# Attention prologue: the first normalisation split over two engines, the first Q rotation moved from GpSimd to the Vector engine, and the first Q moved SBUF to SBUF with a semaphore per head

A Trainium2 kernel in raw Bass, reviewed for correctness before it was run.

## The reference

~~~python
import numpy as np
import jax
import jax.numpy as jnp
def _softmax(x, axis=-1):
    return jax.nn.softmax(x, axis=axis)
def _gelu(x):
    return jax.nn.gelu(x, approximate=True)
def _silu(x):
    return jax.nn.silu(x)
def _sigmoid(x):
    return jax.nn.sigmoid(x)
def _layernorm(x, axis=-1, eps=1e-05):
    m = jnp.mean(x, axis=axis, keepdims=True)
    v = jnp.var(x, axis=axis, keepdims=True)
    return (x - m) / jnp.sqrt(v + eps)
def _scatter_add(tgt, idx, src, axis=0):
    return tgt.at[idx].add(src)
def _segment_sum(src, seg, n):
    return jax.ops.segment_sum(src, seg, n)
kernel_name = 'mk_early_fusion_d1_tok_img1024_r4_a8685e'
def setup_inputs(seed: int=0):
    np.random.seed(seed)
    _w = jnp.asarray
    def _rec_inputs():
        import jax
        import jax.numpy as jnp
        _rk = jax.random.key(seed)
        x = -0.00150118 + 0.499729 * jax.random.normal(jax.random.fold_in(_rk, 1), (8, 256, 64, 2), jnp.float32)
        txt = 0.00326275 + 2.8086 * jax.random.normal(jax.random.fold_in(_rk, 2), (8, 512, 256), jnp.float32)
        return (x, txt)
    x, txt = _rec_inputs()
    def _L0_tok_setup():
        import jax, jax.numpy as jnp
        import numpy as np
        import math
        H = 256
        N = 64
        CH = 1
        SEQ_L = 256
        key = jax.random.key(seed)
        k1, k2, k3, k4 = jax.random.split(key, 4)
        log_dt = jax.random.uniform(k1, (H,), dtype=jnp.float32, minval=math.log(0.001), maxval=math.log(0.1))
        inv_A_real = jnp.log(0.5 * jnp.ones((H, N), jnp.float32)) + 0.1 * jax.random.normal(k2, (H, N), dtype=jnp.float32)
        A_imag = jnp.broadcast_to(math.pi * jnp.arange(N, dtype=jnp.float32), (H, N)).copy()
        B_ri = jax.random.normal(k3, (H, N, 2), dtype=jnp.float32) * 0.5
        C_ri = jax.random.normal(k4, (CH, H, N, 2), dtype=jnp.float32) * 0.5
        return {'log_dt': log_dt, 'inv_A_real': inv_A_real, 'A_imag': A_imag, 'B_ri': B_ri, 'C_ri': C_ri, 'L': SEQ_L}
    _L0_tok_all = _L0_tok_setup()
    _L0_tok_in = {k: v for k, v in _L0_tok_all.items() if k in ('log_dt', 'inv_A_real', 'A_imag', 'B_ri')}
    del _L0_tok_all
    def _L0_attn_setup():
        import jax, jax.numpy as jnp
        import numpy as np
        H, KV, DH = (16, 4, 64)
        def _rotate_half(t):
            t1, t2 = (t[..., :DH // 2], t[..., DH // 2:])
            return jnp.concatenate([-t2, t1], axis=-1)
        key = jax.random.key(seed)
        k1, k2, k3, k4, k5 = jax.random.split(key, 5)
        B, L, D = (1, 1024, 256)
        s = 0.02
        return {'x': jax.random.normal(k1, (B, L, D), dtype=jnp.float32), 'Wq': jax.random.normal(k2, (D, H * DH), dtype=jnp.float32) * s, 'Wk': jax.random.normal(k3, (D, KV * DH), dtype=jnp.float32) * s, 'Wv': jax.random.normal(k4, (D, KV * DH), dtype=jnp.float32) * s, 'Wo': jax.random.normal(k5, (H * DH, D), dtype=jnp.float32) * s}
    _L0_attn_all = _L0_attn_setup()
    _L0_attn_in = {k: v for k, v in _L0_attn_all.items() if k in ('Wq', 'Wk', 'Wv', 'Wo')}
    del _L0_attn_all
    def _L0_ffn_setup():
        import jax, jax.numpy as jnp
        import numpy as np
        HIDDEN = 256
        NUM_EXPERTS = 8
        TOP_K = 2
        B, S = (4, 256)
        key = jax.random.key(seed)
        ks = jax.random.split(key, 8)
        H, E = (HIDDEN, NUM_EXPERTS)
        sc = lambda fan_in: 1.0 / np.sqrt(fan_in)
        x = jax.random.normal(ks[0], (B, S, H), dtype=jnp.float32)
        Wr = jax.random.uniform(ks[1], (H, E), minval=-sc(H), maxval=sc(H), dtype=jnp.float32)
        br = jax.random.uniform(ks[2], (E,), minval=-sc(H), maxval=sc(H), dtype=jnp.float32)
        W1 = jax.random.uniform(ks[3], (E, H, 2 * H), minval=-sc(H), maxval=sc(H), dtype=jnp.float32)
        b1 = jax.random.uniform(ks[4], (E, 2 * H), minval=-sc(H), maxval=sc(H), dtype=jnp.float32)
        W2 = jax.random.uniform(ks[5], (E, 2 * H, H), minval=-sc(2 * H), maxval=sc(2 * H), dtype=jnp.float32)
        b2 = jax.random.uniform(ks[6], (E, H), minval=-sc(2 * H), maxval=sc(2 * H), dtype=jnp.float32)
        return {'x': x, 'Wr': Wr, 'br': br, 'W1': W1, 'b1': b1, 'W2': W2, 'b2': b2}
    _L0_ffn_all = _L0_ffn_setup()
    _L0_ffn_in = {k: v for k, v in _L0_ffn_all.items() if k in ('Wr', 'br', 'W1', 'b1', 'W2', 'b2')}
    del _L0_ffn_all
    return {'x': x, 'txt': txt, 'L0_tok_log_dt': _L0_tok_in['log_dt'], 'L0_tok_inv_A_real': _L0_tok_in['inv_A_real'], 'L0_tok_A_imag': _L0_tok_in['A_imag'], 'L0_tok_B_ri': _L0_tok_in['B_ri'], 'L0_attn_Wq': _L0_attn_in['Wq'], 'L0_attn_Wk': _L0_attn_in['Wk'], 'L0_attn_Wv': _L0_attn_in['Wv'], 'L0_attn_Wo': _L0_attn_in['Wo'], 'L0_ffn_Wr': _L0_ffn_in['Wr'], 'L0_ffn_br': _L0_ffn_in['br'], 'L0_ffn_W1': _L0_ffn_in['W1'], 'L0_ffn_b1': _L0_ffn_in['b1'], 'L0_ffn_W2': _L0_ffn_in['W2'], 'L0_ffn_b2': _L0_ffn_in['b2']}
def reference(x, txt, L0_tok_log_dt, L0_tok_inv_A_real, L0_tok_A_imag, L0_tok_B_ri, L0_attn_Wq, L0_attn_Wk, L0_attn_Wv, L0_attn_Wo, L0_ffn_Wr, L0_ffn_br, L0_ffn_W1, L0_ffn_b1, L0_ffn_W2, L0_ffn_b2):
    import jax
    import jax.numpy as jnp
    def _L0_tok_ref(log_dt, inv_A_real, A_imag, B_ri, C_ri, L):
        import jax, jax.numpy as jnp
        import numpy as np
        import math
        H = 256
        N = 64
        CH = 1
        SEQ_L = 256
        dt = jnp.exp(log_dt)
        A = -jnp.exp(inv_A_real) + 1j * A_imag
        B = B_ri[..., 0] + 1j * B_ri[..., 1]
        C = C_ri[..., 0] + 1j * C_ri[..., 1]
        dtA = A * dt[:, None]
        dA = (1.0 + dtA / 2) / (1.0 - dtA / 2)
        C_term = C * B[None]
        log_dA = jnp.log(dA)
        V = jnp.exp(log_dA[:, :, None] * jnp.arange(L))
        K = 2.0 * jnp.einsum('chn,hnl->chl', C_term, V).real
        return K.astype(jnp.float32)
    def _L0_attn_ref(x, Wq, Wk, Wv, Wo):
        import jax, jax.numpy as jnp
        import numpy as np
        H, KV, DH = (16, 4, 64)
        def _rotate_half(t):
            t1, t2 = (t[..., :DH // 2], t[..., DH // 2:])
            return jnp.concatenate([-t2, t1], axis=-1)
        B, L, D = x.shape
        G = H // KV
        q = (x @ Wq).reshape(B, L, H, DH)
        k = (x @ Wk).reshape(B, L, KV, DH)
        v = (x @ Wv).reshape(B, L, KV, DH)
        inv_freq = 1.0 / 10000.0 ** (jnp.arange(0, DH, 2, dtype=jnp.float32) / DH)
        t = jnp.arange(L, dtype=jnp.float32)
        freqs = t[:, None] * inv_freq[None, :]
        emb = jnp.concatenate([freqs, freqs], axis=-1)[None, :, None, :]
        cos, sin = (jnp.cos(emb), jnp.sin(emb))
        q = q * cos + _rotate_half(q) * sin
        k = k * cos + _rotate_half(k) * sin
        qg = q.reshape(B, L, KV, G, DH)
        scale = DH ** (-0.5)
        attn = jnp.einsum('bqkgd,bskd->bkgqs', qg, k) * scale
        attn = jax.nn.softmax(attn, axis=-1)
        out = jnp.einsum('bkgqs,bskd->bqkgd', attn, v).reshape(B, L, H * DH)
        return out @ Wo
    def _L0_ffn_ref(x, Wr, br, W1, b1, W2, b2):
        import jax, jax.numpy as jnp
        import numpy as np
        HIDDEN = 256
        NUM_EXPERTS = 8
        TOP_K = 2
        B, S = (4, 256)
        B_, S_, H = x.shape
        xf = x.reshape(-1, H)
        logits = xf @ Wr + br
        topk_w, topk_idx = jax.lax.top_k(logits, TOP_K)
        topk_w = jax.nn.softmax(topk_w, axis=-1)
        gate = jnp.sum(jax.nn.one_hot(topk_idx, NUM_EXPERTS, dtype=xf.dtype) * topk_w[..., None], axis=1)
        h = jax.nn.relu(jnp.einsum('th,ehf->etf', xf, W1) + b1[:, None, :])
        y = jnp.einsum('etf,efh->eth', h, W2) + b2[:, None, :]
        out = jnp.einsum('te,eth->th', gate, y)
        return out.reshape(B_, S_, H)
    h = _L0_tok_ref(L0_tok_log_dt, L0_tok_inv_A_real, L0_tok_A_imag, L0_tok_B_ri, x, 256)
    h = jnp.concatenate([h, txt], axis=1)
    h = h + _L0_attn_ref(_layernorm(h, axis=-1), L0_attn_Wq, L0_attn_Wk, L0_attn_Wv, L0_attn_Wo)
    h = h + _L0_ffn_ref(_layernorm(h, axis=-1), L0_ffn_Wr, L0_ffn_br, L0_ffn_W1, L0_ffn_b1, L0_ffn_W2, L0_ffn_b2)
    return h
_drawn_inputs = setup_inputs
def setup_inputs(seed=0):
    import zlib
    import numpy as np
    out = dict(_drawn_inputs(seed))
    spreads = {}
    factors = {'L0_tok_inv_A_real': 2.679,
     'L0_attn_Wq': 8.0,
     'L0_attn_Wk': 8.0,
     'L0_attn_Wv': 8.0,
     'L0_attn_Wo': 8.0,
     'L0_ffn_br': 27.488,
     'L0_ffn_b1': 58.103,
     'L0_ffn_b2': 30.701,
     'L0_ffn_Wr': 2.799,
     'L0_ffn_W1': 3.988,
     'L0_ffn_W2': 3.003}
    for name, (base, spread) in spreads.items():
        noise = np.random.default_rng([zlib.crc32(name.encode()), seed]).standard_normal(out[name].shape)
        drawn = base * np.exp(spread * noise) if base else spread * noise
        out[name] = jnp.asarray(drawn.astype(out[name].dtype))
    for name, factor in factors.items():
        out[name] = (out[name] * factor).astype(out[name].dtype)
    return out
~~~

## The kernel before

This version passed the check below.

Parts that the change does not touch are left out, as marked.

~~~python
import math
from contextlib import ExitStack
import numpy as np
import concourse.bass as bass
from concourse import mybir
P = 128
NB, SEQ, D = 8, 768, 256
IMG, TXT = 256, 512
NS = 64
HEADS, KV, DH = 16, 4, 64
GH = HEADS // KV
TT = SEQ // P
IT = IMG // P
KC = D // P
TOK = NB * SEQ
NE, FF, TOPK = 8, 512, 2
FC = FF // P
EPS = 1e-5
LOADED = (5 * KC + 2) * 16
NIT = NB * KV
STRIDE = TOK + P
SLOTS = NE * STRIDE
NT = TOK * TOPK // P + NE
DX = D + 8
# ... lines 25 to 28 left out
ALU = mybir.AluOpType
ACT = mybir.ActivationFunctionType
AX = mybir.AxisListType
# ... lines 32 to 43 left out
def vandermonde(nc, sem, io, ident, img_d, acc2_d, wq, wk, wv, wr, br, loaded):
    AN, BN = 4, 64
    GM = NB * AN
    HH = IMG // P
    SL = 16
    SQUARE = [8, 16, 32]
    LOG2E, MAGIC = 1.4426950408889634, 12582912.0
    LN2HI, LN2LO = 0.693359375, -2.12194440e-4
    with ExitStack() as ctx:
        def sb(name, shape, dt=F32):
            return ctx.enter_context(nc.sbuf_tensor(name, shape, dt))
# ... lines 55 to 74 left out
        ps = ctx.enter_context(nc.psum_tensor("ps_v", [P, 8, 512], F32))
# ... lines 76 to 83 left out
        with nc.Block() as block:
            @block.sync
            def _(sp):
# ... lines 87 to 92 left out
                for c in range(KC):
                    rows = slice(P * c, P * c + P)
                    sp.dma_start(wv[:, c], io["Wv"][rows]).then_inc(loaded, 16)
                    for h in range(2):
                        half = slice(DH // 2 * h, DH // 2 * (h + 1))
                        for w, name in ((wk, "Wk"), (wq, "Wq")):
                            sp.dma_start(w[:, c, h].rearrange("p (x d) -> p x d", d=DH // 2),
                                         io[name][rows].rearrange("p (x d) -> p x d", d=DH)[:, :, half]).then_inc(loaded, 16)
                sp.dma_start(wr[:], io["Wr"].rearrange("(k p) n -> p k n", p=P)).then_inc(loaded, 16)
                sp.dma_start(br[:], io["br"].unsqueeze(0).to_broadcast([P, NE])).then_inc(loaded, 16)
                out = img_d.rearrange("c (q j) (a b) -> j a c q b", j=4, a=AN)
                for hh in range(HH):
                    sp.wait_ge(bank_out, 4 * (hh + 1))
                    for j in range(4):
                        for a in range(AN):
                            row = AN * NB * j + NB * a
                            sp.dma_start(out[j, a][:, hh * 32:hh * 32 + 32, :], kt[row:row + NB, hh * 32:hh * 32 + 32, :]).then_inc(stored, 16)
                sp.wait_ge(stored, 16 * HH * 4 * AN)
                sp.wait_ge(loaded, LOADED)
            @block.gpsimd
# ... lines 113 to 168 left out
            def _(v):
# ... lines 170 to 199 left out
                mark(v.scalar_tensor_tensor(out=zim[:], in0=w, scalar=2.0, in1=rden, op0=ALU.mult, op1=ALU.mult))
                v.tensor_scalar(b2[:], bri[:], 2.0, None, ALU.mult).then_inc(nat_ready, 1)
                mark(v.memset(wre[:, :, 0], 1.0))
                mark(v.memset(wim[:, :, 0], 0.0))
# ... lines 204 to 239 left out
                for q in range(4):
# ... lines 241 to 249 left out
                    mark(v.tensor_tensor(gre[:, heads], t1, t2, ALU.add))
                    v.tensor_tensor(gim[:, heads], t4, t3, ALU.subtract).then_inc(g_ready, 1)
                    v.wait_ge(g_ready, q + 1)
def attention(nc, sem, io, ident, img_d, oT_d, wq, wk, wv, loaded):
    STEPS = GH * TT
    HALF = SEQ // 2
    QD = 32
    NQ, NJ = P // QD, SEQ // QD
    HALFSTEPS = STEPS // 2
    RING = 4
    HH = DH // 2
    TURN = [(0, 0), (0, 1), (1, 0), (1, 1)]
    Q_JOBS = [("q", c, h) for c, h in TURN]
    K_JOBS = [("k", c, h) for c, h in TURN]
    N_JOBS = [("n", n, 0) for n in range(3)]
    V_JOBS = [("v", n, 0) for n in range(TT // 2)]
    JOBS = [Q_JOBS, Q_JOBS + N_JOBS, Q_JOBS + K_JOBS, Q_JOBS + V_JOBS]
    FIRST = N_JOBS + K_JOBS + Q_JOBS + Q_JOBS
    FIRST_AT = {"n": 0, "k": 3, "q": 7, "q1": 11}
    JOB_AT = {0: [], 4: [19, 21, 23, 25], 7: [19, 19, 21, 21, 23, 23, 25], 8: [19, 19, 21, 21, 23, 23, 25, 25]}
    GROUP = 3
    GROUP_AT = {2 * n + 3: n for n in range(NJ // GROUP)}
    O_AT = {18: (0, 1), 19: (2, 3)}
    INV_AT = 7
    STATS_AT = [(KV - 2, 19), (KV - 2, 21), (KV - 2, 23)]
    STATS_1_AT = [(0, 17), (0, 19), (0, 21)]
    LINKS = 6
    NORMS = 2 * TT + 15
    Q_MOVES, K_MOVES, V_MOVES, V_STORES = 4, 4, NQ, NQ
    with ExitStack() as ctx:
        def sb(name, shape, dt=F32):
            return ctx.enter_context(nc.sbuf_tensor(name, shape, dt))
        table = sb("a_table", [P, 2, SEQ])
        x, st, mv = sb("a_x", [P, TT, D]), sb("a_st", [P, TT, 6]), sb("a_mv", [P, TT, 2])
        ve, y, y2 = sb("a_ve", [P, TT]), sb("a_y", [P, TT]), sb("a_y2", [P, TT])
        xT = sb("a_xT", [P, KC, SEQ])
        raw = sb("a_raw", [P, 4, 2, HALF])
        prod = sb("a_prod", [P, 4, HALF])
        qp, kp = sb("a_qp", [P, 2, SEQ]), sb("a_kp", [P, 2, SEQ])
        qT = sb("a_qT", [P, 2, GH, SEQ])
        kT = sb("a_kT", [P, 2, HALF])
        vraw, vrep = sb("a_vraw", [P, KV, TT, DH]), sb("a_vrep", [P, NQ, TT, DH])
        nmax, rsum = sb("a_nmax", [P, RING]), sb("a_rsum", [P, 2, STEPS])
        inv, invT = sb("a_inv", [P, QD]), sb("a_invT", [P, QD])
# ... lines 294 to 296 left out
        o = sb("a_o", [P, 2, TT, NQ, QD])
        inv_d = nc.dram_tensor("inv_d", (QD, NQ, QD), F32, kind="Internal").ap()
        q_d = nc.dram_tensor("q_d", (P, 2, SEQ), F32, kind="Internal").ap()
        v_d = nc.dram_tensor("v_d", (2, KV, QD, NQ, TT, DH), F32, kind="Internal").ap()
        S = ctx.enter_context(nc.psum_tensor("ps_s", [P, 2, 2, 512], F32))
        O = ctx.enter_context(nc.psum_tensor("ps_o", [P, NQ, 512], F32))
        table_in, x_in, norm_dve, norm_ready = sem("a_table_in"), sem("a_x_in"), sem("a_norm_dve"), sem("a_norm_ready")
        x_done, x_out, v_in, set_ready = (sem(f"a_{n}") for n in ("x_done", "x_out", "v_in", "set_ready"))
        q_stored, v_stored = sem("a_q_stored"), sem("a_v_stored")
        part = {"q": sem("a_q_part"), "k": sem("a_k_part")}
        q_in, k_in = ([sem(f"a_{n}_in{q}") for q in range(2)] for n in "qk")
        scores_ready, max_ready, exp_ready, t_ready, pv_done = (sem(f"a_{n}") for n in ("scores_ready", "max_ready", "exp_ready", "t_ready", "pv_done"))
        inv_made, inv_ready, inv_stored, inv_in = (sem(f"a_{n}") for n in ("inv_made", "inv_ready", "inv_stored", "inv_in"))
        o_out, o_done, o_stored = sem("a_o_out"), sem("a_o_done"), sem("a_o_stored")
        def wait(eng, s, value):
            if not isinstance(value, int) or value > 0:
                eng.wait_ge(s, value)
        def pause(eng, s, value):
            if not isinstance(value, int) or value > 0:
                hold(eng, s, value)
# ... lines 317 to 325 left out
        def jobs(b, g):
# ... lines 327 to 330 left out
            return JOBS[g]
        def job_no(b, g, n):
            return len(FIRST) + sum(len(jobs(*divmod(i, KV))) for i in range(b * KV + g)) + n
        def jobs_before(b, g, n):
            if (b, g) == (0, 0):
                return FIRST_AT["q1"] + n
# ... lines 337 to 339 left out
        def v_made(b):
            return job_no(b - 1, KV - 1, len(JOBS[KV - 1])) if b else job_no(0, 0, len(V_JOBS))
        def jobs_at(b, g, s):
            found = []
            for late in (STEPS, 0):
                bb, gg = divmod(b * KV + g - (late > 0), KV)
                if bb >= 0:
                    rows = jobs(bb, gg)
                    found += [(bb, gg, n, rows[n]) for n in range(len(rows)) if JOB_AT[len(rows)][n] == s + late]
            return found
        def stats_at(b, g, s):
            if (b, g) == (0, 0):
                return [(1, n) for n, at in enumerate(STATS_1_AT) if at == (g, s)]
            return [(b + 2, n) for n, at in enumerate(STATS_AT) if at == (g, s) and b + 2 < NB]
        def where(s):
            return s // HALFSTEPS, s % HALFSTEPS // TT, s % TT
        def turned(par, s):
            return probT[:, s, :, :] if par else probT[:, :, s, :]
        def keys(par, c, j, rows):
            half = slice(HALFSTEPS * c, HALFSTEPS * c + HALFSTEPS)
            return probT[rows, half, j, :] if par else probT[rows, j, half, :]
        def rotate(eng, job, c, number, scratch, made, free):
            done, base = part[job], number * LINKS
            tok = slice(HALF * c, HALF * c + HALF)
            slot = 2 * (job == "k") + c
            lower, upper, cos, sin = raw[:, slot, 0, :], raw[:, slot, 1, :], table[:, 0, tok], table[:, 1, tok]
            out = qp if job == "q" else kp
            eng.wait_ge(x_out, made)
            for n, (a, f) in enumerate(((lower, cos), (upper, sin), (upper, cos), (lower, sin))):
                eng.tensor_tensor(scratch[n], a, f, ALU.mult).then_inc(done, 1)
            eng.wait_ge(done, base + 4)
            if free:
                eng.wait_ge(*free)
            eng.tensor_tensor(out[:, 0, tok], scratch[0], scratch[1], ALU.subtract).then_inc(done, 1)
            eng.tensor_tensor(out[:, 1, tok], scratch[2], scratch[3], ALU.add).then_inc(done, 1)
            eng.wait_ge(done, base + LINKS)
        def stats(eng, n, at):
            k = Tally(eng, norm_dve, n * NORMS)
            k.n = (0, TT // 2, TT, 2 * TT + 3, 2 * TT + 7, 2 * TT + 11)[at]
            link = k.link
            def refine():
                link(eng.tensor_tensor(y2[:], y[:], y[:], ALU.mult))
                link(eng.tensor_tensor(y2[:], y2[:], ve[:], ALU.mult))
                link(eng.tensor_scalar(y2[:], y2[:], -0.5, 1.5, ALU.mult, ALU.add))
                link(eng.tensor_tensor(y[:], y[:], y2[:], ALU.mult))
            if at == 0:
                eng.wait_ge(x_in, n * 32 + 32)
                if n:
# ... lines 388 to 391 left out
            elif at == 2:
                eng.wait_ge(norm_dve, k.base + k.n)
                for t in range(TT):
                    k.mark(eng.bn_aggr(mv[:, t, :], st[:, t, :]))
                eng.wait_ge(norm_dve, k.base + k.n)
                link(eng.tensor_scalar(ve[:], mv[:, :, 1], EPS, None, ALU.add))
                link(eng.tensor_scalar(y[:].bitcast(I32), ve[:].bitcast(I32), 1, None, ALU.arith_shift_right))
                link(eng.tensor_scalar(y[:].bitcast(I32), y[:].bitcast(I32), -1.0, float(0x5f3759df), ALU.mult, ALU.add))
            elif at == 3:
                eng.wait_ge(norm_dve, k.base + k.n)
                refine()
            else:
                refine()
        with nc.Block() as block:
            @block.sync
            def _(sp):
                def load(b):
                    sp.dma_start(x[:, 0:IT, :], img_d[b].rearrange("(t p) d -> p t d", p=P)).then_inc(x_in, 16)
                    sp.dma_start(x[:, IT:TT, :], io["txt"][b].rearrange("(t p) d -> p t d", p=P)).then_inc(x_in, 16)
                def move_k(par, g):
                    for r in range(2):
                        for h in range(2):
                            at = DH * r + HH * h
                            sp.dma_start(kT[at:at + HH, par, :], kp[HH * g:HH * g + HH, h, HALF * r:HALF * r + HALF]).then_inc(k_in[par], 16)
                def store_q(b, g):
                    i = b * KV + g
                    hold(sp, part["q"], (i + 1) * (2 * LINKS) + 2 * LINKS)
                    hold(sp, q_in[g % 2], (b * 2 + (g // 2 + 1)) * (Q_MOVES * 16))
                    sp.dma_start(q_d, qp[:]).then_inc(q_stored, 16)
                def load_q(par, i):
                    hold(sp, q_stored, i * 16 + 16)
                    for r in range(2):
                        for h in range(2):
                            at = DH * r + HH * h
                            sp.dma_start(qT[at:at + HH, par], q_d[:, h, :].rearrange("(j p) s -> p j s", p=HH)).then_inc(q_in[par], 16)
                def store_v(b):
                    hold(sp, x_out, v_made(b))
                    pause(sp, v_in, (b - 1) * (KV * V_MOVES * 16))
                    for n in range(NQ):
                        sp.dma_start(v_d[b % 2, :, :, n].rearrange("g r t d -> r g t d"), vraw[QD * n:QD * n + QD]).then_inc(v_stored, 16)
                def move_v(b, g):
                    pause(sp, pv_done, (b * KV + g) * NJ)
                    hold(sp, v_stored, b * (V_STORES * 16) + V_STORES * 16)
                    for q in range(NQ):
                        sp.dma_start(vrep[QD * q:QD * q + QD], v_d[b % 2, g]).then_inc(v_in, 16)
                def move_inv(i):
# ... lines 438 to 442 left out
                    for c in range(2):
                        sp.dma_start(invrow[DH * c:DH * c + DH].rearrange("p h t q s -> p (h t q s)"),
                                     inv_d[HALFSTEPS * c:HALFSTEPS * c + HALFSTEPS].rearrange("n q s -> (n q s)").unsqueeze(0).to_broadcast([DH, HALFSTEPS * P])).then_inc(inv_in, 16)
                def store(i):
                    hold(sp, o_done, i + 1)
                    sp.dma_start(oT_d[i], o[:].rearrange("p h t q s -> p h (t q s)")).then_inc(o_stored, 16)
                def iteration(b, g):
# ... lines 450 to 468 left out
                    if g == KV - 1 and not last_it(i):
                        hold(sp, part["k"], b * (2 * LINKS) + 4 * LINKS)
                        move_k(0, 0)
                    if first_it(i):
                        store_v(b)
                    move_v(b, g)
                    if not first_it(i):
                        store(i - 1)
                def drain():
                    move_inv(NIT - 1)
                    store(NIT - 1)
                    hold(sp, o_stored, NIT * 16)
                load(0)
                sp.dma_start(table[:], io["rotary"]).then_inc(table_in, 16)
                hold(sp, part["k"], 2 * LINKS)
                move_k(0, 0)
                hold(sp, part["q"], 2 * LINKS)
                sp.dma_start(q_d, qp[:]).then_inc(q_stored, 16)
                load_q(0, 0)
                loop(sp, iteration, drain)
            @block.tensor
            def _(pe):
                def project(X, job, c, h, xn, g):
                    if job == "n":
                        for m in range(4):
                            k, t = (4 * c + m) // TT, (4 * c + m) % TT
                            last = pe.transpose(X[:, P * m:P * m + P], x[:, t, P * k:P * k + P], ident[:])
                    elif job == "v":
                        for t in range(2):
                            tok = slice(P * (2 * c + t), P * (2 * c + t) + P)
                            for k in range(KC):
                                last = pe.matmul(X[:, KV * DH * t:KV * DH * (t + 1)], xn[:, k, tok], wv[:, k, :], start=(k == 0), stop=(k == KC - 1))
                    else:
                        for k in range(KC):
                            w = wq[:, k, h, P * g:P * g + P] if job == "q" else wk[:, k, h, :]
                            last = pe.matmul(X[:, 0:HALF], w, xn[:, k, HALF * c:HALF * c + HALF], start=(k == 0), stop=(k == KC - 1))
                    last.then_inc(x_done, 1)
                def scores(b, g, s):
                    i, par = b * KV + g, g % 2
                    c, hp, t = where(s)
                    if s == 0:
                        pe.wait_ge(k_in[par], (b * 2 + (g // 2 + 1)) * (K_MOVES * 16))
                        pe.wait_ge(q_in[par], (b * 2 + (g // 2 + 1)) * (Q_MOVES * 16))
                    wait(pe, exp_ready, i * STEPS + s - 1)
                    for r in range(2):
                        rows = slice(DH * r, DH * r + DH)
                        last = pe.matmul(S[:, s % 2, r, 0:HALF], qT[rows, par, 2 * hp + c, P * t:P * t + P], kT[rows, par, :], start=True, stop=True)
                    last.then_inc(scores_ready, 1)
                def values(par, j):
                    for c in range(2):
                        for q in range(NQ):
                            rows = slice(QD * q, QD * q + QD)
                            last = pe.matmul(O[DH * c:DH * c + DH, q, 0:HALF], vrep[rows, j % NQ, j // NQ, :], keys(par, c, j, rows),
                                             start=(j == 0), stop=(j == NJ - 1))
                    last.then_inc(pv_done, 1)
                def group(b, g, n):
                    i, par = b * KV + g - 1, (g + 1) % 2
                    if n == 0:
                        pe.wait_ge(t_ready, i * STEPS + STEPS)
                        pe.wait_ge(v_in, i * (V_MOVES * 16) + V_MOVES * 16)
                        pe.wait_ge(x_out, job_no(b, g, 0))
                    for j in range(GROUP * n, GROUP * n + GROUP):
                        values(par, j)
                def iteration(b, g):
                    i = b * KV + g
                    for s in range(STEPS):
                        scores(b, g, s)
                        if s in GROUP_AT and not first_it(i):
                            group(b, g, GROUP_AT[s])
                        for bb, gg, n, (job, c, h) in jobs_at(b, g, s):
                            if n < NQ and (bb or gg):
                                pe.wait_ge(o_out, (bb * KV + gg) * NQ + (n + 1 - NQ))
                            pe.wait_ge(x_out, job_no(bb, gg, n - NQ + 1))
                            if (job, c) == ("n", 0):
                                pe.wait_ge(norm_ready, bb + 2)
                            project(O[:, n % NQ], job, c, h, xT, (gg + 2) % KV)
                def drain():
                    for n in range(NJ // GROUP):
                        group(NB - 1, KV, n)
                pe.wait_ge(norm_ready, 1)
                pe.wait_ge(loaded, LOADED)
                for n, (job, c, h) in enumerate(FIRST):
                    wait(pe, x_out, len(N_JOBS) if n == len(N_JOBS) else n - NQ + 1)
                    project(O[:, n % NQ], job, c, h, xT, 0 if n < FIRST_AT["q1"] else 1)
                pe.wait_ge(x_out, FIRST_AT["q1"])
                loop(pe, iteration, drain)
            @block.scalar
            def _(act):
                def evacuate(X, n, job, c, h, free):
                    act.wait_ge(x_done, n + 1)
                    if free:
                        act.wait_ge(*free)
                    if job == "n":
                        out = act.activation(xT[:].rearrange("p c s -> p (c s)")[:, 4 * P * c:4 * P * (c + 1)], X, ACT.Copy)
                    elif job == "v":
# ... lines 564 to 568 left out
                    out.then_inc(x_out, 1)
                def exps(i, par, s):
                    act.wait_ge(max_ready, i * STEPS + s + 1)
                    wait(act, t_ready, i * STEPS + s - RING + 1)
                    act.activation(prob[:, s % RING, :].rearrange("p (r k) -> p r k", r=2), S[:, s % 2, :, 0:HALF], ACT.Exp,
                                   bias=nmax[:, s % RING:s % RING + 1], scale=1.0,
                                   accum_out=rsum[:, par, s:s + 1]).then_inc(exp_ready, 1)
                def copy_o(i, q):
                    if q == 0:
                        act.wait_ge(pv_done, i * NJ + NJ)
                        wait(act, o_stored, i * 16)
                    act.activation(o[:, :, :, q, :], O[:, q, 0:HALF].rearrange("p (h t s) -> p h t s", h=2, t=TT), ACT.Copy).then_inc(o_out, 1)
                def copies(b, g, s):
                    for bb, gg, n, (job, c, h) in jobs_at(b, g, s):
# ... lines 583 to 604 left out
                def drain():
                    exps(NIT - 1, 1, STEPS - 1)
                    for q in range(NQ):
                        copy_o(NIT - 1, q)
                for n, (job, c, h) in enumerate(FIRST):
                    free = (part["q"], (c + 1) * LINKS) if n >= FIRST_AT["q1"] and h == 0 else None
                    evacuate(O[:, n % NQ], n, job, c, h, free)
                loop(act, iteration, drain)
            @block.gpsimd
            def _(pool):
                scratch = [prod[:, n, :] for n in range(4)]
                def normalise(n):
                    if n > 0:
                        for at in range(3, 6):
                            stats(pool, n, at)
                    hold(pool, norm_dve, n * NORMS + NORMS)
                    for t in range(TT):
                        last = pool.tensor_scalar(x[:, t, :], x[:, t, :], mv[:, t, 0:1], y[:, t:t + 1], ALU.subtract, ALU.mult)
                    last.then_inc(norm_ready, 1)
                def scale_o(i):
                    pool.wait_ge(o_out, i * NQ + NQ)
                    pool.wait_ge(inv_in, i * 32 + 32)
                    flat = o[:].rearrange("p h t q s -> p (h t q s)")
                    pool.tensor_tensor(flat, flat, invrow[:].rearrange("p h t q s -> p (h t q s)"), ALU.mult).then_inc(o_done, 1)
                def iteration(b, g):
                    i = b * KV + g
                    if not last_batch(b) and g == 1:
                        normalise(b + 1)
                    if not last_it(i):
                        for c in range(2):
                            rotate(pool, "q", c, i * 2 + (2 + c), scratch, jobs_before(b, g, 2 * c + 2), (q_stored, i * 16 + 16))
                    if g == KV - 1 and not last_batch(b):
                        for c in range(2):
                            rotate(pool, "k", c, b * 2 + (2 + c), scratch, job_no(b, 2, len(Q_JOBS) + 2 * c + 2), (k_in[1], (b * 2 + 2) * (K_MOVES * 16)))
                    if not first_it(i):
                        scale_o(i - 1)
                normalise(0)
                pool.wait_ge(table_in, 16)
                for c in range(2):
                    rotate(pool, "q", c, c, scratch, FIRST_AT["q"] + 2 * c + 2, None)
                loop(pool, iteration, lambda: scale_o(NIT - 1))
            @block.vector
            def _(v):
                def maxima(i, s):
                    v.wait_ge(scores_ready, i * STEPS + s + 1)
                    v.tensor_reduce(nmax[:, s % RING:s % RING + 1], S[:, s % 2, :, 0:HALF], AX.XY, ALU.max, negate=True).then_inc(max_ready, 1)
                def turn(i, par, s):
                    v.wait_ge(exp_ready, i * STEPS + s + 1)
                    if not first_it(i):
                        v.wait_ge(pv_done, i * NJ + (s + 1 - NJ))
                    v.transpose(turned(par, s), prob[:, s % RING, :]).then_inc(t_ready, 1)
                def invert(i, par):
                    wait(v, inv_stored, i * (16 * NQ))
                    v.reciprocal(inv[:, 0:STEPS], rsum[:, par, :]).then_inc(inv_made, 1)
                    v.wait_ge(inv_made, i + 1)
                    v.transpose(invT[:], inv[:]).then_inc(inv_ready, 1)
                def iteration(b, g):
                    i, par = b * KV + g, g % 2
                    for s in range(STEPS):
                        maxima(i, s)
                        if s % 2 and s > 1:
                            for n in (s - 3, s - 2):
                                turn(i, par, n)
                        elif s % 2 and not first_it(i):
                            for n in (STEPS - 2, STEPS - 1):
                                turn(i - 1, 1 - par, n)
                        if s == INV_AT and not first_it(i):
                            invert(i - 1, 1 - par)
                        for n, at in stats_at(b, g, s):
                            stats(v, n, at)
                def drain():
                    for n in (STEPS - 2, STEPS - 1):
                        turn(NIT - 1, 1, n)
                    invert(NIT - 1, 1)
                for at in range(6):
                    stats(v, 0, at)
                v.memset(inv[:], 1.0).then_inc(set_ready, 1)
                v.wait_ge(set_ready, 1)
                v.wait_ge(table_in, 16)
                flat = probT[:].rearrange("p a b q -> p (a b q)")
                for c in range(2):
                    rotate(v, "k", c, c, [flat[:, HALF * n:HALF * n + HALF] for n in range(4)], FIRST_AT["k"] + 2 * c + 2, None)
                loop(v, iteration, drain)
def route(nc, sem, io, ident, img_d, oT_d, xs_d, acc_d, h1, run, base, exp_i, src_i, tail_i, held_by, wo, wr, br, weights, weights_in):
    w2, b1, b2 = weights
    with ExitStack() as ctx:
        def sb(name, shape, dt=F32):
            return ctx.enter_context(nc.sbuf_tensor(name, shape, dt))
        below, ones = sb("r_below", [P, P]), sb("r_ones", [P, P])
        eight = sb("r_eight", [P, NE])
        oT = sb("r_oT", [P, 2, KV, 2, SEQ])
        st, mv = sb("r_st", [P, TT, 6]), sb("r_mv", [P, TT, 2])
        ve, sd, y, y2, rstd = (sb(f"r_s{n}", [P, TT]) for n in range(5))
        xn = sb("r_xn", [P, 2, TT, DX])
# ... lines 699 to 710 left out
        A = ctx.enter_context(nc.psum_tensor("ps_ra", [P, 3, 512], F32))
        XT = ctx.enter_context(nc.psum_tensor("ps_rx", [P, 3, 512], F32))
        L = ctx.enter_context(nc.psum_tensor("ps_rl", [P, 512], F32))
        C = ctx.enter_context(nc.psum_tensor("ps_rc", [P, 2, TT, NE], F32))
# ... lines 715 to 725 left out
        TURN_AT, LOGITS_AT = 2, 3
        NORM, PICK, PLACE = 2 * TT + 4, 2 * TT + 4, TT + 7
# ... lines 728 to 735 left out
        with nc.Block() as block:
# ... lines 737 to 765 left out
            def _(pool):
# ... lines 767 to 780 left out
                with pool.Fori(0, NB // 2) as k:
                    for q in range(2):
                        hold(pool, idx_ready, k * 2 + q + 2)
                        for t in range(TT):
                            for e in range(TOPK):
                                pool.indirect_dma_start(out=xs_d, out_offset=bass.IndirectOffsetOnAxis(ap=idx[:, q, e, t:t + 1], axis=0),
                                                        in_=xn[:, q, t, :], in_offset=None).then_inc(scattered[q], 16)
                        pool.wait_ge(scattered[q], k * (TT * TOPK * 16) + TT * TOPK * 16)
                        pool.nop().then_inc(xn_free, 1)
# ... lines 790 to 866 left out
            def _(v):
                def add(b, q, t):
# ... lines 869 to 873 left out
                    if t > 0:
                        hold(v, h1_ready, b * TT + t + 3)
                        v.bn_stats(st[:, t - 1, :], h1[:, b, t - 1, :]).then_inc(norm_dve, 1)
                def norm(b, q):
                    k = Tally(v, norm_dve, b * NORM)
                    k.n = TT
                    hold(v, norm_dve, k.base + k.n)
                    for t in range(TT):
                        k.mark(v.bn_aggr(mv[:, t, :], st[:, t, :]))
                    v.wait_ge(norm_dve, k.base + k.n)
                    v.tensor_scalar(ve[:], mv[:, :, 1], EPS, None, ALU.add).then_inc(var_ready, 1)
                    v.wait_ge(sd_ready, b + 1)
                    k.link(v.reciprocal(y[:], sd[:]))
# ... lines 887 to 896 left out
                def choose(b):
# ... lines 898 to 913 left out
                    v.tensor_tensor(mask[:], hot[:, 0], hot[:, 1], ALU.add).then_inc(mask_ready, 1)
                    v.tensor_tensor(dl[:], m8[:, :, 1], m8[:, :, 0], ALU.subtract).then_inc(gap_ready, 1)
                def place(b, q):
                    k = Tally(v, place_dve, b * PLACE)
# ... lines 918 to 985 left out
def experts(nc, sem, io, ident, xs_d, acc_d, acc2_d, exp_i, src_i, held_by, weights):
    RING = 4
    w2, b1, b2 = weights
    with ExitStack() as ctx:
        def sb(name, shape, dt=F32):
            return ctx.enter_context(nc.sbuf_tensor(name, shape, dt))
# ... lines 992 to 996 left out
        X = ctx.enter_context(nc.psum_tensor("ps_ex", [P, 2, 512], F32))
        H = ctx.enter_context(nc.psum_tensor("ps_eh", [P, 2, 512], F32))
        Y = ctx.enter_context(nc.psum_tensor("ps_ey", [P, 2, 512], F32))
# ... lines 1000 to 1003 left out
        gate_dve, gate_ready, bias_ready = sem("e_gate_dve"), sem("e_gate_ready"), sem("e_bias_ready")
        def wait(eng, s, value):
            if not isinstance(value, int) or value > 0:
                eng.wait_ge(s, value)
# ... lines 1008 to 1015 left out
        def more(j, ahead):
            return not (isinstance(j, int) and j + ahead >= NT)
        def at(table, j):
            return table[0:1, bass.ds(j, 1)]
        with nc.Block() as block:
# ... lines 1021 to 1040 left out
            def _(pe):
                def turn_x(j, n):
                    q = n % 2
                    pe.wait_ge(x_in[n], (j >> 2) * 16 + 16)
                    wait(pe, xT_ready, j - 1)
                    for c in range(KC):
                        last = pe.transpose(X[:, q, P * c:P * c + P], x[:, n, P * c:P * c + P], ident[:])
                    last.then_inc(xt_done, 1)
                def up(j, n):
                    q = n % 2
                    pe.wait_ge(w1_in[n], (j >> 2) * 16 + 16)
                    pe.wait_ge(xT_ready, j + 1)
                    wait(pe, hT_ready, j - 1)
                    for f in range(FC):
                        for c in range(KC):
                            last = pe.matmul(H[:, q, P * f:P * f + P], w1[:, n, c, P * f:P * f + P], xT[:, q, P * c:P * c + P], start=(c == 0), stop=(c == KC - 1))
                    last.then_inc(h_done, 1)
                def down(j, q, ex):
                    pe.wait_ge(hT_ready, j + 1)
                    wait(pe, y_ready, j - 1)
                    for c in range(FC):
                        last = pe.matmul(Y[:, q, 0:D], hT[:, q, P * c:P * c + P], w2[:, bass.ds(ex, 1), c, :], start=(c == 0), stop=(c == FC - 1))
# ... lines 1063 to 1076 left out
            def _(act):
                def copy_x(j, q):
                    act.wait_ge(xt_done, j + 1)
                    wait(act, h_done, j - 1)
                    act.activation(xT[:, q, :], X[:, q, 0:D], ACT.Copy).then_inc(xT_ready, 1)
                def relu_h(j, n):
                    q = n % 2
                    act.wait_ge(b1_ready, j + 1)
                    act.wait_ge(h_done, j + 1)
                    wait(act, y_done, j - 1)
                    for f in range(FC):
                        last = act.activation(hT[:, q, P * f:P * f + P], H[:, q, P * f:P * f + P], ACT.Relu, bias=b1_now[:, n, f:f + 1], scale=1.0)
# ... lines 1089 to 1097 left out
            def _(pool):
                def tile(j, n):
# ... lines 1100 to 1103 left out
                    pool.indirect_dma_start(out=(acc_d, acc2_d)[q], out_offset=bass.IndirectOffsetOnAxis(ap=row_i[:, n:n + 1], axis=0),
                                            in_=y[:, n, :], in_offset=None, compute_op=ALU.add).then_inc(added[q], 16)
                loop(pool, tile)
                for q in range(2):
                    pool.wait_ge(added[q], NT // 2 * 16)
            @block.vector
            def _(v):
                def bias_h(j, n):
                    ex = v.value_load(at(exp_i, j), min_val=0, max_val=NE - 1)
                    wait(v, hT_ready, j - RING + 1)
                    v.tensor_copy(b1_now[:, n, :], b1[:, bass.ds(ex, 1), :].rearrange("p o f -> p (o f)")).then_inc(b1_ready, 1)
                def bias_y(j, n):
# ... lines 1116 to 1119 left out
                    hold(v, bias_ready, j + 1)
                    v.tensor_scalar(y[:, n, :], y[:, n, :], gate[:, n:n + 1], None, ALU.mult).then_inc(y_ready, 1)
                def gates(j, n):
                    hold(v, x_in[n], (j >> 2) * 16 + 16)
# ... lines 1124 to 1138 left out
def program(nc, x, txt, log_dt, inv_A_real, A_imag, B_ri, Wq, Wk, Wv, Wo, Wr, br, W1, b1, W2, b2, rotary, out):
    io = dict(x=x, txt=txt, log_dt=log_dt, inv_A_real=inv_A_real, A_imag=A_imag, B_ri=B_ri, Wo=Wo, Wr=Wr, br=br,
              W1=W1, b1=b1, W2=W2, b2=b2, rotary=rotary, Wq=Wq, Wk=Wk, Wv=Wv)
    img_d = nc.dram_tensor("img_d", (NB, IMG, D), F32, kind="Internal").ap()
    oT_d = nc.dram_tensor("oT_d", (NIT, P, 2, SEQ), F32, kind="Internal").ap()
    acc_d = nc.dram_tensor("acc_d", (TOK + P, D), F32, kind="Internal").ap()
    acc2_d = nc.dram_tensor("acc2_d", (TOK + P, D), F32, kind="Internal").ap()
    xs_d = nc.dram_tensor("xs_d", (SLOTS, DX), F32, kind="Internal").ap()
    with ExitStack() as ctx:
        def sb(name, shape, dt=F32):
            return ctx.enter_context(nc.sbuf_tensor(name, shape, dt))
        def sem(name):
            return ctx.enter_context(nc.semaphore(name))
        ident = sb("ident", [P, P])
        wr, br = sb("wr", [P, KC, NE]), sb("br", [P, NE])
        with ExitStack() as held:
            def early(name, shape):
                return held.enter_context(nc.sbuf_tensor(name, shape, F32))
# ... lines 1157 to 1165 left out
        with ExitStack() as held:
            def weight(name, shape):
                return held.enter_context(nc.sbuf_tensor(name, shape, F32))
# ... lines 1169 to 1195 left out
def rotary_tables():
# ... lines 1197 to 1199 left out
    return np.ascontiguousarray(np.tile(np.stack([np.cos(angle), np.sin(angle)], 1), (P // (DH // 2), 1, 1)).astype(f))
_INS = ["x", "txt", "L0_tok_log_dt", "L0_tok_inv_A_real", "L0_tok_A_imag", "L0_tok_B_ri",
        "L0_attn_Wq", "L0_attn_Wk", "L0_attn_Wv", "L0_attn_Wo",
        "L0_ffn_Wr", "L0_ffn_br", "L0_ffn_W1", "L0_ffn_b1", "L0_ffn_W2", "L0_ffn_b2"]
def kernel(**inputs):
# ... lines 1205 to 1210 left out
    for name, a in [(n, inputs[n]) for n in _INS] + [("rotary", rotary_tables())]:
        a = _np.ascontiguousarray(a)
        arrays[f"in_{name}_dram"] = a
        args.append(nc.dram_tensor(f"in_{name}_dram", a.shape, _mybir.dt.from_np(a.dtype), kind="ExternalInput").ap())
    args.append(nc.dram_tensor("out_0_dram", (NB, SEQ, D), F32, kind="ExternalOutput").ap())
# ... lines 1216 to 1219 left out
~~~

## The change

The change shortens the start of the attention phase, before the first score matmul can run. The Vector engine takes four of the six token tiles of the first layer norm, and it rotates the first Q as well as the first K, so the slower GpSimd engine leaves the critical path. The first Q no longer makes a round trip through `q_d`: it is copied from `qp` straight into `qT`, head by head in the order the scores use them, so the first scores wait only for their own head. The later counts on `q_stored` and `q_in` drop by one load to match.

~~~diff
--- before.py
+++ after.py
@@ -273,8 +273,9 @@
     INV_AT = 7
     STATS_AT = [(KV - 2, 19), (KV - 2, 21), (KV - 2, 23)]
     STATS_1_AT = [(0, 17), (0, 19), (0, 21)]
     LINKS = 6
+    ON_POOL = 2
     NORMS = 2 * TT + 15
     Q_MOVES, K_MOVES, V_MOVES, V_STORES = 4, 4, NQ, NQ
     with ExitStack() as ctx:
         def sb(name, shape, dt=F32):
@@ -302,8 +303,9 @@
         O = ctx.enter_context(nc.psum_tensor("ps_o", [P, NQ, 512], F32))
         table_in, x_in, norm_dve, norm_ready = sem("a_table_in"), sem("a_x_in"), sem("a_norm_dve"), sem("a_norm_ready")
         x_done, x_out, v_in, set_ready = (sem(f"a_{n}") for n in ("x_done", "x_out", "v_in", "set_ready"))
         q_stored, v_stored = sem("a_q_stored"), sem("a_v_stored")
+        q_first, norm_first = [sem(f"a_q_first{j}") for j in range(GH)], sem("a_norm_first")
         part = {"q": sem("a_q_part"), "k": sem("a_k_part")}
         q_in, k_in = ([sem(f"a_{n}_in{q}") for q in range(2)] for n in "qk")
         scores_ready, max_ready, exp_ready, t_ready, pv_done = (sem(f"a_{n}") for n in ("scores_ready", "max_ready", "exp_ready", "t_ready", "pv_done"))
         inv_made, inv_ready, inv_stored, inv_in = (sem(f"a_{n}") for n in ("inv_made", "inv_ready", "inv_stored", "inv_in"))
@@ -350,8 +352,10 @@
         def stats_at(b, g, s):
             if (b, g) == (0, 0):
                 return [(1, n) for n, at in enumerate(STATS_1_AT) if at == (g, s)]
             return [(b + 2, n) for n, at in enumerate(STATS_AT) if at == (g, s) and b + 2 < NB]
+        def q_loads(i):
+            return (i // 2 + i % 2) * (Q_MOVES * 16)
         def where(s):
             return s // HALFSTEPS, s % HALFSTEPS // TT, s % TT
         def turned(par, s):
             return probT[:, s, :, :] if par else probT[:, :, s, :]
@@ -367,10 +371,10 @@
             eng.wait_ge(x_out, made)
             for n, (a, f) in enumerate(((lower, cos), (upper, sin), (upper, cos), (lower, sin))):
                 eng.tensor_tensor(scratch[n], a, f, ALU.mult).then_inc(done, 1)
             eng.wait_ge(done, base + 4)
-            if free:
-                eng.wait_ge(*free)
+            for f in free:
+                eng.wait_ge(*f)
             eng.tensor_tensor(out[:, 0, tok], scratch[0], scratch[1], ALU.subtract).then_inc(done, 1)
             eng.tensor_tensor(out[:, 1, tok], scratch[2], scratch[3], ALU.add).then_inc(done, 1)
             eng.wait_ge(done, base + LINKS)
         def stats(eng, n, at):
@@ -415,12 +419,12 @@
                             sp.dma_start(kT[at:at + HH, par, :], kp[HH * g:HH * g + HH, h, HALF * r:HALF * r + HALF]).then_inc(k_in[par], 16)
                 def store_q(b, g):
                     i = b * KV + g
                     hold(sp, part["q"], (i + 1) * (2 * LINKS) + 2 * LINKS)
-                    hold(sp, q_in[g % 2], (b * 2 + (g // 2 + 1)) * (Q_MOVES * 16))
+                    pause(sp, q_in[g % 2], q_loads(i))
                     sp.dma_start(q_d, qp[:]).then_inc(q_stored, 16)
                 def load_q(par, i):
-                    hold(sp, q_stored, i * 16 + 16)
+                    hold(sp, q_stored, i * 16)
                     for r in range(2):
                         for h in range(2):
                             at = DH * r + HH * h
                             sp.dma_start(qT[at:at + HH, par], q_d[:, h, :].rearrange("(j p) s -> p j s", p=HH)).then_inc(q_in[par], 16)
@@ -482,10 +486,13 @@
                 sp.dma_start(table[:], io["rotary"]).then_inc(table_in, 16)
                 hold(sp, part["k"], 2 * LINKS)
                 move_k(0, 0)
                 hold(sp, part["q"], 2 * LINKS)
-                sp.dma_start(q_d, qp[:]).then_inc(q_stored, 16)
-                load_q(0, 0)
+                for j in (0, 2, 1, 3):
+                    for r in range(2):
+                        for h in range(2):
+                            at = DH * r + HH * h
+                            sp.dma_start(qT[at:at + HH, 0, j, :], qp[HH * j:HH * j + HH, h, :]).then_inc(q_first[j], 16)
                 loop(sp, iteration, drain)
             @block.tensor
             def _(pe):
                 def project(X, job, c, h, xn, g):
@@ -507,9 +514,11 @@
                     i, par = b * KV + g, g % 2
                     c, hp, t = where(s)
                     if s == 0:
                         pe.wait_ge(k_in[par], (b * 2 + (g // 2 + 1)) * (K_MOVES * 16))
-                        pe.wait_ge(q_in[par], (b * 2 + (g // 2 + 1)) * (Q_MOVES * 16))
+                        wait(pe, q_in[par], q_loads(i))
+                    if first_it(i) and t == 0:
+                        pe.wait_ge(q_first[2 * hp + c], 64)
                     wait(pe, exp_ready, i * STEPS + s - 1)
                     for r in range(2):
                         rows = slice(DH * r, DH * r + DH)
                         last = pe.matmul(S[:, s % 2, r, 0:HALF], qT[rows, par, 2 * hp + c, P * t:P * t + P], kT[rows, par, :], start=True, stop=True)
@@ -545,8 +554,9 @@
                 def drain():
                     for n in range(NJ // GROUP):
                         group(NB - 1, KV, n)
                 pe.wait_ge(norm_ready, 1)
+                pe.wait_ge(norm_first, 1)
                 pe.wait_ge(loaded, LOADED)
                 for n, (job, c, h) in enumerate(FIRST):
                     wait(pe, x_out, len(N_JOBS) if n == len(N_JOBS) else n - NQ + 1)
                     project(O[:, n % NQ], job, c, h, xT, 0 if n < FIRST_AT["q1"] else 1)
@@ -617,9 +627,9 @@
                     if n > 0:
                         for at in range(3, 6):
                             stats(pool, n, at)
                     hold(pool, norm_dve, n * NORMS + NORMS)
-                    for t in range(TT):
+                    for t in range(TT if n else ON_POOL):
                         last = pool.tensor_scalar(x[:, t, :], x[:, t, :], mv[:, t, 0:1], y[:, t:t + 1], ALU.subtract, ALU.mult)
                     last.then_inc(norm_ready, 1)
                 def scale_o(i):
                     pool.wait_ge(o_out, i * NQ + NQ)
@@ -631,18 +641,16 @@
                     if not last_batch(b) and g == 1:
                         normalise(b + 1)
                     if not last_it(i):
                         for c in range(2):
-                            rotate(pool, "q", c, i * 2 + (2 + c), scratch, jobs_before(b, g, 2 * c + 2), (q_stored, i * 16 + 16))
+                            rotate(pool, "q", c, i * 2 + (2 + c), scratch, jobs_before(b, g, 2 * c + 2), [(q_stored, i * 16)] if i else [(q_first[j], 64) for j in range(GH)])
                     if g == KV - 1 and not last_batch(b):
                         for c in range(2):
-                            rotate(pool, "k", c, b * 2 + (2 + c), scratch, job_no(b, 2, len(Q_JOBS) + 2 * c + 2), (k_in[1], (b * 2 + 2) * (K_MOVES * 16)))
+                            rotate(pool, "k", c, b * 2 + (2 + c), scratch, job_no(b, 2, len(Q_JOBS) + 2 * c + 2), [(k_in[1], (b * 2 + 2) * (K_MOVES * 16))])
                     if not first_it(i):
                         scale_o(i - 1)
                 normalise(0)
                 pool.wait_ge(table_in, 16)
-                for c in range(2):
-                    rotate(pool, "q", c, c, scratch, FIRST_AT["q"] + 2 * c + 2, None)
                 loop(pool, iteration, lambda: scale_o(NIT - 1))
             @block.vector
             def _(v):
                 def maxima(i, s):
@@ -677,14 +685,19 @@
                         turn(NIT - 1, 1, n)
                     invert(NIT - 1, 1)
                 for at in range(6):
                     stats(v, 0, at)
+                v.wait_ge(norm_dve, NORMS)
+                for t in range(ON_POOL, TT):
+                    last = v.tensor_scalar(x[:, t, :], x[:, t, :], mv[:, t, 0:1], y[:, t:t + 1], ALU.subtract, ALU.mult)
+                last.then_inc(norm_first, 1)
                 v.memset(inv[:], 1.0).then_inc(set_ready, 1)
                 v.wait_ge(set_ready, 1)
                 v.wait_ge(table_in, 16)
                 flat = probT[:].rearrange("p a b q -> p (a b q)")
-                for c in range(2):
-                    rotate(v, "k", c, c, [flat[:, HALF * n:HALF * n + HALF] for n in range(4)], FIRST_AT["k"] + 2 * c + 2, None)
+                for job in "kq":
+                    for c in range(2):
+                        rotate(v, job, c, c, [flat[:, HALF * n:HALF * n + HALF] for n in range(4)], FIRST_AT[job] + 2 * c + 2, [])
                 loop(v, iteration, drain)
 def route(nc, sem, io, ident, img_d, oT_d, xs_d, acc_d, h1, run, base, exp_i, src_i, tail_i, held_by, wo, wr, br, weights, weights_in):
     w2, b1, b2 = weights
     with ExitStack() as ctx:
~~~

## The check

The check is the build for the chip, then a run in the instruction-level simulator with its race detector on. The run must end, and the outputs must be finite and agree with the reference within bounds. The ways it can end:

A. it passes
B. a data race: two accesses to the same memory (SBUF, PSUM or DRAM) that nothing orders, a PSUM bank conflict among them
C. a semaphore race: a wait that different increments can meet, or an increment or clear that is not ordered with a wait and can change what the wait sees
D. deadlock or hang: instructions wait on each other for ever, whether the build finds the cycle, the simulator stops, or the run times out
E. NaN or inf turns up in an output or on the way
F. wrong values: finite, but they differ from the reference by more than the check allows
G. a read of memory that was never written or still holds another tile's data, or an access out of bounds
H. the build refuses the kernel: no space, an operand or instruction that the hardware rules do not allow, or a check of the builder such as low-precision accumulation
I. the chip stops the program with an error

## The review, before the run

**Recounted semaphores.** `q_in[0]` loses its initial load. Iteration `i` then needs `i//2 + i%2` loads, so i=1 gives 1, i=2 gives 1 and i=3 gives 2. This matches `q_loads`, and the zero at i=0 is skipped by `wait` and `pause`. `q_stored` reaches 16 after the store for iteration 1, so `hold(sp, q_stored, i * 16)` in `load_q` and the `i * 16` in the GpSimd `rotate` agree. Each `q_first[j]` gets four DMAs of 16, which is 64.

**Head order and layout.** Head `2*hp + c` at t == 0 runs 0, 2, 1, 3 at s = 0, 6, 12, 18, the order of the DMAs. `qT[at:at+HH, 0, j, :] <- qp[HH*j:HH*j+HH, h, :]` is the same mapping as the old `(j p) s -> p j s`. Safe.

**Normalisation split.** The Vector engine waits `norm_dve >= NORMS`, then writes tiles 2..5. GpSimd writes tiles 0..1. PE waits on both `norm_ready` and `norm_first` before the transposes. Later `mv` and `y` writes come after scores, which follow those waits. Safe.

**Scratch.** The K and Q rotations on the Vector engine reuse `probT`, and each ends with `eng.wait_ge(done, base + LINKS)`. GpSimd uses `prod`. No overlap.

**`part["q"]`: the least trusted place.** Before the change GpSimd did every Q rotation, so program order kept this count in sequence. Now the Vector engine makes increments 1..12 (numbers 0 and 1) and GpSimd makes those from 13 on (number 2, base 12). Something must hold GpSimd's first increment until the Vector engine's twelfth.

- GpSimd in iteration (0,0) enters `rotate` with `made = jobs_before(0, 0, 2) = FIRST_AT["q1"] + 2 = 13`. It waits `x_out >= 13` and at once issues four multiplies, each with `.then_inc(done, 1)`. The new `q_first` waits in `free` come only after those multiplies.
- `x_out` reaches 13 when ScalarE has evacuated jobs 0..12. Among these only job 11 (`c=0, h=0`) has a `free` wait, and it is `part["q"] >= 6`. The wait for 12 belongs to job 13, which GpSimd does not need yet.
- So GpSimd is ordered after the Vector engine's c=0 rotation only. The c=1 rotation (base 6) is unordered with GpSimd's multiplies.

Three waits become ambiguous. The Vector engine's `wait_ge(done, 10)` can be met by GpSimd's multiplies instead of its own four. Its closing wait for 12 can be met likewise. `hold(sp, part["q"], 2 * LINKS)` can pass at 6 + 4 + 2 with GpSimd increments among them, so the DMAs may read the second half of `qp` before the Vector engine's subtract and add have written it. GpSimd's own wait for 16 is mixed as well.

The overlap is also real in time. When c=0 ends, job 11 starts on ScalarE and c=1 starts on the Vector engine, since `x_out >= 11` already holds. By the rate in the Trainium skill ("ScalarE: Activation LUTs"), two 384-column copies take about 1 us. By the rate in "VectorE: DVE Perf Modes", the six Vector operations of c=1 take about 3.3 us. GpSimd therefore starts incrementing while c=1 is in flight.

**Deadlock.** ScalarE job 11 waits on the Vector engine's c=0, which needs only `x_out >= 9`. `q_first` needs SP, which needs `part["q"]`. No cycle was found, and mixed increments only release waits early.

**Build.** There are five more semaphores, and the SBUF-to-SBUF DMAs take partitions from dim 0. No new buffers.

The fault is a counting semaphore fed by two unordered engines. A detector that checks which increments can meet a wait should name it first. Failing that, the early read of `qp` would appear as a data race or wrong values.

A 8%, B 14%, C 70%, D 2%, E 1%, F 3%, G 1%, H 1%, I 0%.

Forecast: C

## The result

The version failed with a semaphore race.

~~~text
SemaphoreRace: DVE (I-15947) waits for semaphore $133 a_q_part >= 10, which can be met by DVE (I-15942) (incremented it to 7), DVE (I-15943) (incremented it to 8), DVE (I-15944) (incremented it to 9), DVE (I-15945) (incremented it to 10) and also by Pool (I-14766) (incremented it to 11), Pool (I-14767) (incremented it to 12), Pool (I-14768) (incremented it to 13), Pool (I-14769) (incremented it to 14): on hardware the wait may pass after either.
~~~

## The repair

A later version passed the same check. Against the failing version:

~~~diff
--- before.py
+++ after.py
@@ -644,18 +644,19 @@
                         for c in range(2):
                             rotate(pool, "q", c, i * 2 + (2 + c), scratch, jobs_before(b, g, 2 * c + 2), [(q_stored, i * 16)] if i else [(q_first[j], 64) for j in range(GH)])
                     if g == KV - 1 and not last_batch(b):
                         for c in range(2):
                             rotate(pool, "k", c, b * 2 + (2 + c), scratch, job_no(b, 2, len(Q_JOBS) + 2 * c + 2), [(k_in[1], (b * 2 + 2) * (K_MOVES * 16))])
                     if not first_it(i):
                         scale_o(i - 1)
                 normalise(0)
                 pool.wait_ge(table_in, 16)
+                pool.wait_ge(part["q"], 2 * LINKS)
                 loop(pool, iteration, lambda: scale_o(NIT - 1))
             @block.vector
             def _(v):
                 def maxima(i, s):
                     v.wait_ge(scores_ready, i * STEPS + s + 1)
                     v.tensor_reduce(nmax[:, s % RING:s % RING + 1], S[:, s % 2, :, 0:HALF], AX.XY, ALU.max, negate=True).then_inc(max_ready, 1)
                 def turn(i, par, s):
                     v.wait_ge(exp_ready, i * STEPS + s + 1)
                     if not first_it(i):
~~~

## Why

**The lines.** After the change two engines raise `part["q"]`. The Vector engine runs the first Q rotations with `for job in "kq":`, as numbers 0 and 1, which own counts 1 to 12 (`LINKS = 6`). GpSimd starts at number 2, base 12, in its first loop trip. `rotate` waits on totals (`eng.wait_ge(done, base + 4)`), so no increment of another engine may be able to stand in for one that the total is meant to count. Before the change GpSimd made all of these increments in program order.

**What orders the two engines.** Besides `norm_dve` and `table_in`, which the Q rotations do not raise, GpSimd waits before its first multiply only for `eng.wait_ge(x_out, made)`, with `made = jobs_before(0, 0, 2)` = 11 + 2 = 13. Thirteen evacuations cover jobs 0 to 12. Among those, only job 11 carries a wait on Q, `(part["q"], (c + 1) * LINKS)` with c = 0, which is 6. The wait for 12 belongs to job 13. GpSimd is therefore ordered after the Vector engine's c = 0 rotation and not after c = 1. The new `q_first` waits do not help, because `for f in free:` comes after the four multiplies and their increments.

**The message.** For c = 1 the base is 6, so the Vector engine waits for 6 + 4 = 10. Its own multiplies took the count to 7, 8, 9 and 10. Four Pool increments took it to 11, 12, 13 and 14, which fits the four multiplies of GpSimd's first rotation. Nothing orders those four after the wait, so either group can meet it.

**Why `part["k"]` is not affected.** It too is raised by both engines, in the passing version as well. GpSimd's first K rotation waits for evacuations of jobs that PE issues after the first scores. Those scores wait for `k_in`, hence for `move_k(0, 0)`, hence for `hold(sp, part["k"], 2 * LINKS)`. That chain covers all twelve K increments. The second set of Q jobs in `FIRST` runs before any score, so Q has no such chain.

**The repair.** It adds one line, `pool.wait_ge(part["q"], 2 * LINKS)`, before GpSimd's loop. GpSimd adds nothing until the count is 12, and until then only the Vector engine can raise it. The waits for 6, 10 and 12 on the Vector engine, ScalarE and SP then have one producer. This is a real ordering and not a silenced check. It adds no cycle: the Vector engine's c = 1 rotation needs `x_out` at 11, and GpSimd's part in that is `norm_ready`, raised earlier. All other lines of the repair diff are context.

**Not settled.** Only the first report is shown. Whether the early read of `qp` by the first Q moves also happened in that run is not shown. The body of `hold` is left out; it is taken here to wait for the count it is given.

## On a chip

It could do harm on a chip, by the code: SP's `hold(sp, part["q"], 2 * LINKS)` can reach 12 on GpSimd's increments, and the DMAs into `qT` may then read the second token half of `qp` before the Vector engine's subtract and add have written it. ScalarE's wait for 12 before job 13 can pass early in the same way, and its copy may then overwrite the half of `raw` that the c = 1 multiplies still read. The wait for 10 can also pass before the last product is visible, but the add that reads that product comes after the subtract, and the Trainium skill, "VectorE: DVE Perf Modes", reports that one Vector operation in between removed the stale reads it measured, so harm by that route is not shown. No chip run is shown.

## The review in hindsight

The review was right in letter and place. The deciding step was to ask, for a semaphore that had gained a second incrementing engine, what holds "GpSimd's first increment until the Vector engine's twelfth". It then worked `made` out as 13 and found that the wait for 12 "belongs to job 13". It also saw that `q_first` is waited on after the multiplies, and it named `wait_ge(done, 10)`, the very wait in the tool message.

The count in "Three waits become ambiguous" leaves out ScalarE's wait for 12 before job 13, which GpSimd's increments can also help to meet. One further sentence is wrong: "GpSimd's own wait for 16 is mixed as well." At that wait GpSimd has issued four increments and the Vector engine can give at most twelve, so 16 needs all sixteen and is exact. The ambiguous waits there are those for 10 and 12. Neither slip touches the forecast.

## What to carry to other kernels

When work moves from one engine to another, list every semaphore that the work raises and see whether it now has two incrementing engines. For each total that is waited on, unless it needs every increment that both engines can have made by then, find what keeps each increment that could stand in for one that the total is meant to count behind the wait, or behind all those that it counts. Look at where that wait stands in the code: a wait placed after the first increments does not protect the count. A sibling semaphore with the same pattern may be safe only through a longer chain, so trace each one separately.
